# Group-normalised single-head spatial self-attention with output projection and residual

A Trainium2 kernel in raw Bass, and a series of changes to it. Each change is traced through the code, then its result is given.

A prologue multiplies the projection weights pairwise into `g` and `u`, folds the biases into small vectors, and normalises the first image. Each of the 16 images then runs 32 tensor-engine units through the three PSUM banks of `ring` (transformed keys, scores of both halves, values) and accumulates the attention output in the four banks of `av`. The large operands are kept as a high and a low FP32R part, so each of their products is three matmuls. The scalar engine writes most high parts and the exponentials, the vector engine writes most low parts, tile reductions, scaling and the residual, GpSimd reduces across partitions and writes low parts of `h`, and the sync engine moves data by DMA. Ordering between engines is by explicit semaphores; in the image loop the awaited counts grow with the image index.

## The inputs

The reference program's inputs, by name, type and shape:

~~~text
x: float32 [16, 512, 32, 32]
L0_conv_gn_w: float32 [512]
L0_conv_gn_b: float32 [512]
L0_conv_qkv_w: float32 [1536, 512]
L0_conv_qkv_b: float32 [1536]
L0_conv_out_w: float32 [512, 512]
L0_conv_out_b: float32 [512]
~~~

## The kernel

This version passes the check below.

~~~python
from contextlib import ExitStack
import numpy as np
import concourse.bass as bass
from concourse import mybir
FP32 = mybir.dt.float32
FP32R = mybir.dt.float32r
BF16 = mybir.dt.bfloat16
ALU = mybir.AluOpType
ACT = mybir.ActivationFunctionType
AX = mybir.AxisListType
P = 128
B, C, H, W = 16, 512, 32, 32
N = H * W
GROUPS = 32
EPS = 1e-5
SCALE = 1.0 / float(C) ** 0.5
CT = C // P
MT = N // P
HALF = 512
NB = N // HALF
RING = 3
UNITS = NB * CT + MT + NB * MT
DMA = 16
T0 = 0
S0 = T0 + NB * CT
V0 = S0 + MT
S1 = V0 + MT
SCORES = (S0, S1)
BQ, BK, BV, GW, GB, BO = (CT * i for i in range(6))
def attention_kernel(nc, x, wq, wk, wv, wo_t, cols, block_avg, out):
    x_v = x.rearrange("b (k p) n -> b p k n", p=P)
    out_v = out.rearrange("b (k p) n -> b p k n", p=P)
    w_v = [[w.rearrange("(k p) n -> p k n", p=P) for w in pair] for pair in ((wk, wq), (wv, wo_t))]
    ctx = ExitStack()
    with ctx:
        def sb(name, shape, dt=FP32):
            return ctx.enter_context(nc.sbuf_tensor(name, shape, dt))
        def ps(name, shape):
            return ctx.enter_context(nc.psum_tensor(name, shape, FP32))
        def sem(name):
            return ctx.enter_context(nc.semaphore(name))
        xs = sb("xs", [P, 2, CT, N])
        h_hi, h_lo = (sb(f"h_{s}", [P, CT, N], FP32R) for s in ("hi", "lo"))
        t_hi, t_lo = (sb(f"t_{s}", [P, CT, N], FP32R) for s in ("hi", "lo"))
        v_hi, v_lo = (sb(f"v_{s}", [P, MT, C], FP32R) for s in ("hi", "lo"))
        p_hi, p_lo = (sb(f"p_{s}", [P, MT, HALF], FP32R) for s in ("hi", "lo"))
        g_hi, g_lo = (sb(f"g_{s}", [P, CT, C], FP32R) for s in ("hi", "lo"))
        u_hi, u_lo = (sb(f"u_{s}", [P, CT, C], FP32R) for s in ("hi", "lo"))
        stage = sb("stage", [P, MT + 1, HALF])
        colpart = sb("colpart", [P, HALF])
        colall = sb("colall", [P, HALF])
        inv = sb("inv", [P, HALF])
        scaled = sb("scaled", [P, 2, HALF])
        col = sb("col", [P, 6 * CT])
        avg = sb("avg", [P, P])
        ones, ones_bf = sb("ones", [P, 1]), sb("ones_bf", [P, 1], BF16)
        stats = sb("stats", [P, CT, NB, 6])
        mv = sb("mv", [P, CT, 2])
        gmean, dmean, spread, veps, rstd, h_scale, shift, h_bias, minus_half = (
            sb(n, [P, CT]) for n in ("gmean", "dmean", "spread", "veps", "rstd", "h_scale", "shift", "h_bias",
                                     "minus_half"))
        keybias = sb("keybias", [P, MT])
        t_bias, k_dir, out_bias = (sb(n, [P, CT]) for n in ("t_bias", "k_dir", "out_bias"))
        bb, bb_sum, bqk = sb("bb", [P, CT]), sb("bb_sum", [P, 1]), sb("bqk", [P, 1])
        ring = ps("ring", [P, RING, HALF])
        av = ps("av", [P, CT, HALF])
        small = ps("small", [P, HALF])
        ps_keybias = small[:, 0:MT]
        ps_mean, ps_var, ps_kd, ps_tb, ps_ob = (small[:, c:c + CT] for c in (16, 24, 32, 40, 48))
        raw = xs[:, 1, :, :].rearrange("p k n -> p (k n)").rearrange("p (k w n) -> p k w n", k=CT, w=2)
        w_hi, w_lo = (p_hi, v_hi), (p_lo, v_lo)
        product_hi, product_lo = (g_hi, u_hi), (g_lo, u_lo)
        product_bank = ([ring[:, 0, :], ring[:, 1, :], ring[:, 2, :], av[:, 0, :]],
                        [av[:, 1, :], av[:, 2, :], av[:, 3, :], av[:, 0, :]])
        product_order = (3, 0, 1, 2)
        h_full = [stage[:, 2 * q:2 * q + 2, :].rearrange("p a n -> p (a n)") for q in range(2)]
        first_full = h_full + [xs[:, 1, 0, :], xs[:, 1, 1, :]]
        h_dot = stage[:, 4:6, :].rearrange("p a n -> p (a n)")
        dot_part = [stage[:, 6 + i, :].bitcast(BF16) for i in range(3)]
        weighted = [scaled[:, 0, :], scaled[:, 1, :], inv[:, :]]
        scaled_at = [scaled[:, 0, :], scaled[:, 1, :], colpart[:, :]]
        s_col = sem("cols_loaded")
        s_w = [[sem(f"weights{w}_loaded{k}") for k in range(CT)] for w in range(2)]
        s_first = [sem(f"first_image_loaded{k}") for k in range(CT)]
        s_x = [sem(f"x_loaded{i}") for i in range(2)]
        s_stored = [sem(f"stored{i}") for i in range(2)]
        s_ones = sem("ones_set")
        s_half = sem("minus_half_set")
        s_whi = sem("weights_hi_done")
        s_wlo = [sem(f"weights{w}_lo_done") for w in range(2)]
        s_weighted = [sem(f"rows_weighted{v}") for v in range(3)]
        s_chunk = sem("chunk_weighted")
        s_prod = sem("weight_product_done")
        s_prod_hi, s_prod_lo = sem("product_hi_done"), sem("product_lo_done")
        s_bb, s_bqk = sem("bias_dot_step"), sem("bias_dot_done")
        s_vec = sem("weight_vector_done")
        s_vec_sb = sem("weight_vectors_copied")
        s_unit = sem("unit_done")
        s_kb = sem("keybias_summed")
        s_kbc = sem("keybias_copied")
        s_mean, s_var = sem("group_mean_done"), sem("group_var_done")
        s_pused = sem("p_tile_used")
        s_bank = sem("av_bank_done")
        s_thi, s_tlo = sem("t_hi_done"), sem("t_lo_done")
        s_vhi, s_vlo = sem("v_hi_done"), sem("v_lo_done")
        s_copied = sem("scores_copied")
        s_sub = sem("max_subtracted")
        s_exp = sem("exp_done")
        s_phi, s_plo = sem("p_hi_done"), sem("p_lo_done")
        s_maxh, s_maxp = sem("max_first_tiles"), sem("max_by_partition")
        s_sumh, s_sump = sem("sum_first_tiles"), sem("sum_by_partition")
        s_maxall, s_sumall = sem("max_all"), sem("sum_all")
        s_inv = sem("inverse_done")
        s_scaled, s_result = sem("output_scaled"), sem("result_done")
        s_stats, s_aggr = sem("stats_done"), sem("channel_stats_done")
        s_norm = sem("norm_step")
        s_rstd = sem("rstd_done")
        s_hf, s_hhi, s_hlo = sem("h_full_done"), sem("h_hi_done"), sem("h_lo_done")
        s_hdot = sem("h_dot_step")
        s_dpart = [sem(f"dot_part{i}_done") for i in range(3)]
        s_drest = sem("dot_rest_done")
        s_carrier = sem("wait_carrier")
        NORM = 8
        def lone_wait(eng, sem, count):
            eng.wait_ge(sem, count)
            eng.sem_inc(s_carrier, 1)
        block = ctx.enter_context(nc.Block())
        @block.sync
        def _(sp):
            def load_weights(w, k):
                for i in range(2):
                    sp.dma_start(raw[:, k, i, :], w_v[w][i][:, k, :]).then_inc(s_w[w][k], DMA)
            load_weights(0, 0)
            sp.dma_start(col[:, :], cols).then_inc(s_col, DMA)
            sp.dma_start(avg[:, :], block_avg).then_inc(s_col, DMA)
            for k in range(1, CT):
                load_weights(0, k)
            for k in range(CT):
                sp.dma_start(xs[:, 0, k, :], x_v[0, :, k, :]).then_inc(s_first[k], DMA)
            for k in range(CT):
                sp.wait_ge(s_wlo[0], k + 1)
                sp.wait_ge(s_weighted[0], k + 1)
                sp.wait_ge(s_weighted[1], k + 1)
                load_weights(1, k)
            sp.wait_ge(s_wlo[1], CT)
            sp.wait_ge(s_weighted[2], CT)
            sp.wait_ge(s_hlo, CT)
            sp.wait_ge(s_hdot, CT)
            sp.dma_start(xs[:, 1, :, :], x_v[1]).then_inc(s_x[1], DMA)
            def image(b, par, load, last=False):
                for nb in range(NB):
                    if last and nb == NB - 1:
                        for c in range(CT):
                            sp.wait_ge(s_result, b * (2 * CT) + CT * nb + c + 1)
                            sp.dma_start(out_v[b, :, c, nb * HALF:(nb + 1) * HALF],
                                         xs[:, par, c, nb * HALF:(nb + 1) * HALF]).then_inc(s_stored[par], DMA)
                        continue
                    sp.wait_ge(s_result, b * (2 * CT) + CT * (nb + 1))
                    sp.dma_start(out_v[b, :, :, nb * HALF:(nb + 1) * HALF],
                                 xs[:, par, :, nb * HALF:(nb + 1) * HALF]).then_inc(s_stored[par], DMA)
                if load:
                    sp.wait_ge(s_stored[par], (b - par) * DMA + 2 * DMA)
                    sp.dma_start(xs[:, par, :, :], x_v[b + 2]).then_inc(s_x[par], DMA)
            with sp.Fori(0, B - 3, 2) as b:
                image(b, 0, True)
                image(b + 1, 1, True)
            image(B - 2, 0, False)
            image(B - 1, 1, False, last=True)
            sp.wait_ge(s_stored[0], B // 2 * 2 * DMA)
            sp.wait_ge(s_stored[1], (B // 2 * 2 - 1 + CT) * DMA)
        @block.tensor
        def _(pe):
            def three(ps_out, st_hi, st_lo, m_hi, m_lo, first, last):
                nc.tensor.matmul(ps_out, st_hi, m_hi, start=first, stop=False)
                nc.tensor.matmul(ps_out, st_hi, m_lo, start=False, stop=False)
                return nc.tensor.matmul(ps_out, st_lo, m_hi, start=False, stop=last)
            def unit(j, stat, mov):
                for k in range(CT):
                    a = three(ring[:, j % RING, :], *stat(k), *mov(k), k == 0, k == CT - 1)
                a.then_inc(s_unit, 1)
            def weight_product(w, k, during={}):
                pe.wait_ge(s_wlo[w], k + 1)
                for i in range(CT):
                    if i in during:
                        during[i]()
                    if w and k == 0 and i == CT - 1:
                        pe.wait_ge(s_prod_lo, 1)
                    cs = slice(i * P, (i + 1) * P)
                    a = three(product_bank[w][i], w_hi[w][:, 2 * k, cs], w_lo[w][:, 2 * k, cs],
                              w_hi[w][:, 2 * k + 1, :], w_lo[w][:, 2 * k + 1, :], k == 0, k == CT - 1)
                    if k == CT - 1:
                        a.then_inc(s_prod, 1)
            def weight_vector(v, dst):
                pe.wait_ge(s_weighted[v], CT)
                for i in range(CT):
                    a = nc.tensor.matmul(dst[:, i:i + 1], weighted[v][:, i * P:(i + 1) * P], ones[:, :],
                                         start=True, stop=True)
                a.then_inc(s_vec, 1)
            def group_mean(n):
                pe.wait_ge(s_aggr, n * CT + CT)
                nc.tensor.matmul(ps_mean, avg[:, :], mv[:, :, 0], start=True, stop=True).then_inc(s_mean, 1)
            def group_var(n):
                pe.wait_ge(s_norm, n * NORM + 4)
                nc.tensor.matmul(ps_var, avg[:, :], spread[:, :], start=True, stop=True).then_inc(s_var, 1)
            for k in range(CT):
                weight_product(0, k)
            pe.wait_ge(s_ones, 2)
            weight_vector(0, ps_kd)
            weight_vector(1, ps_tb)
            def first_mean():
                pe.wait_ge(s_vec_sb, 2)
                pe.wait_ge(s_col, 2 * DMA)
                group_mean(0)
            weight_product(1, 0, {1: first_mean, 3: lambda: group_var(0)})
            weight_product(1, 1)
            weight_product(1, 2)
            pe.wait_ge(s_norm, 5)
            weight_vector(2, ps_ob)
            weight_product(1, 3)
            pe.wait_ge(s_vec_sb, 3)
            pe.wait_ge(s_prod_lo, CT)
            def output_half(b, nb, during={}):
                for m in range(MT):
                    if m in during:
                        during[m]()
                    pe.wait_ge(s_plo, b * (2 * MT) + MT * nb + m + 1)
                    for c in range(CT):
                        if nb == 1 and m == 0:
                            pe.wait_ge(s_scaled, b * (2 * CT) + c + 1)
                        cs = slice(c * P, (c + 1) * P)
                        a = three(av[:, c, :], v_hi[:, m, cs], v_lo[:, m, cs], p_hi[:, m, :], p_lo[:, m, :],
                                  m == 0, m == MT - 1)
                        if m == MT - 1:
                            a.then_inc(s_bank, 1)
                    if nb == 0 and m < MT - 1:
                        a.then_inc(s_pused, 1)
            def image(b, more):
                pe.wait_ge(s_hlo, b * CT + CT)
                for j in range(NB * CT):
                    half, i = j // CT, j % CT
                    if j >= RING:
                        pe.wait_ge(s_tlo, b * 8 + j - RING + 1)
                    unit(T0 + j,
                         lambda k: (g_hi[:, k, i * P:(i + 1) * P], g_lo[:, k, i * P:(i + 1) * P]),
                         lambda k: (h_hi[:, k, half * HALF:(half + 1) * HALF],
                                    h_lo[:, k, half * HALF:(half + 1) * HALF]))
                    if j == CT + 1:
                        for part in range(3):
                            pe.wait_ge(s_dpart[part], b + 1)
                        for m in range(MT):
                            for part in range(3):
                                a = nc.tensor.matmul(ps_keybias[:, m:m + 1], dot_part[part][:, m * P:(m + 1) * P],
                                                     ones_bf[:, :], start=part == 0, stop=part == 2)
                        a.then_inc(s_kb, 1)
                def scores(nb):
                    for m in range(MT):
                        j = SCORES[nb] + m
                        if nb == 0 and m in (0, CT):
                            pe.wait_ge(s_tlo, b * 8 + m + CT)
                        if nb == 0 and m < RING:
                            pe.wait_ge(s_tlo, b * 8 + 8 - RING + m + 1)
                        elif nb == 1 and m < RING:
                            pe.wait_ge(s_vlo, b * 8 + 8 - RING + m + 1)
                        else:
                            pe.wait_ge(s_copied, b * (2 * MT) + MT * nb + m - RING + 1)
                        unit(j,
                             lambda k: (t_hi[:, k, m * P:(m + 1) * P], t_lo[:, k, m * P:(m + 1) * P]),
                             lambda k: (h_hi[:, k, nb * HALF:(nb + 1) * HALF],
                                        h_lo[:, k, nb * HALF:(nb + 1) * HALF]))
                scores(0)
                pe.wait_ge(s_prod_lo, 2 * CT)
                for m in range(MT):
                    if m < RING:
                        pe.wait_ge(s_copied, b * (2 * MT) + MT - RING + m + 1)
                    else:
                        pe.wait_ge(s_vlo, b * 8 + m - RING + 1)
                    unit(V0 + m,
                         lambda k: (h_hi[:, k, m * P:(m + 1) * P], h_lo[:, k, m * P:(m + 1) * P]),
                         lambda k: (u_hi[:, k, :], u_lo[:, k, :]))
                scores(1)
                pe.wait_ge(s_vlo, b * 8 + 8)
                output_half(b, 0, {2: lambda: group_mean(b + 1), 4: lambda: group_var(b + 1)} if more else {})
                output_half(b, 1)
            with pe.Fori(0, B - 1) as b:
                image(b, True)
            image(B - 1, False)
        @block.scalar
        def _(act):
            def part_hi(out, ps_in, bias=0.0):
                return nc.scalar.activation(out, ps_in, ACT.Identity, bias=bias)
            def weight_part(w, k):
                act.wait_ge(s_w[w][k], 2 * DMA)
                nc.scalar.activation(w_hi[w][:, 2 * k:2 * k + 2, :], raw[:, k, :, :], ACT.Copy).then_inc(s_whi, 1)
            def product_part(w, i):
                act.wait_ge(s_prod, w * CT + i + 1)
                part_hi(product_hi[w][:, i, :], product_bank[w][i]).then_inc(s_prod_hi, 1)
            def normed(n, par, k):
                if k == 0:
                    act.wait_ge(s_norm, n * NORM + NORM)
                    act.wait_ge(s_sumh, n * 2)
                    act.wait_ge(s_plo, n * (2 * MT) - MT // 2)
                elif k >= 2:
                    act.wait_ge(s_hlo, n * CT + k - 1)
                    act.wait_ge(s_hdot, n * CT + k - 1)
                for out, done in ((h_full[k % 2], s_hf), (h_hi[:, k, :], s_hhi)):
                    nc.scalar.activation(out, xs[:, par, k, :], ACT.Identity, bias=h_bias[:, k:k + 1],
                                         scale=h_scale[:, k:k + 1]).then_inc(done, 1)
            for k in range(CT):
                weight_part(0, k)
            weight_part(1, 0)
            product_part(0, product_order[0])
            weight_part(1, 1)
            for i in product_order[1:]:
                product_part(0, i)
            weight_part(1, 2)
            weight_part(1, 3)
            act.wait_ge(s_norm, NORM)
            for k in range(CT):
                if k >= 2:
                    act.wait_ge(s_wlo[1], k - 1)
                    act.wait_ge(s_weighted[2], k - 1)
                nc.scalar.activation(first_full[k], xs[:, 0, k, :], ACT.Identity, bias=h_bias[:, k:k + 1],
                                     scale=h_scale[:, k:k + 1]).then_inc(s_hf, 1)
            act.wait_ge(s_hf, CT)
            act.wait_ge(s_hhi, CT - 1)
            nc.scalar.activation(h_hi[:, CT - 1, :], first_full[CT - 1], ACT.Copy).then_inc(s_hhi, 1)
            for i in product_order:
                product_part(1, i)
            act.wait_ge(s_vec_sb, 2)
            act.wait_ge(s_bqk, 1)
            def copy_scores(b, nb):
                for m in range(MT):
                    act.wait_ge(s_unit, b * UNITS + SCORES[nb] + m + 1)
                    if nb == 1 and m in (0, MT // 2):
                        act.wait_ge(s_plo, b * (2 * MT) + m + MT // 2)
                        act.wait_ge(s_sumh if m == 0 else s_sump, b * 2 + 1)
                    nc.scalar.activation(stage[:, m, :], ring[:, (SCORES[nb] + m) % RING, :], ACT.Identity,
                                         bias=keybias[:, m:m + 1]).then_inc(s_copied, 1)
            def exponential(b, nb, m):
                act.wait_ge(s_sub, b * (2 * MT) + MT * nb + m + 1)
                nc.scalar.activation(stage[:, m, :], stage[:, m, :], ACT.Exp, scale=SCALE).then_inc(s_exp, 1)
            def p_part(b, nb, m):
                act.wait_ge(s_exp, b * (2 * MT) + MT * nb + m + 1)
                if nb == 1:
                    if m < MT - 1:
                        act.wait_ge(s_pused, b * (MT - 1) + m + 1)
                    else:
                        act.wait_ge(s_bank, b * (2 * CT) + CT)
                nc.scalar.activation(p_hi[:, m, :], stage[:, m, :], ACT.Copy).then_inc(s_phi, 1)
            def v_part(b, m):
                act.wait_ge(s_unit, b * UNITS + V0 + m + 1)
                part_hi(v_hi[:, m, :], ring[:, (V0 + m) % RING, :]).then_inc(s_vhi, 1)
            def image(b, par, more):
                for j in range(NB * CT):
                    half, i = j // CT, j % CT
                    act.wait_ge(s_unit, b * UNITS + T0 + j + 1)
                    part_hi(t_hi[:, i, half * HALF:(half + 1) * HALF], ring[:, (T0 + j) % RING, :],
                            t_bias[:, i:i + 1]).then_inc(s_thi, 1)
                    if j == 0:
                        act.wait_ge(s_hdot, b * CT + CT)
                        nc.scalar.activation(dot_part[0], h_dot, ACT.Copy).then_inc(s_dpart[0], 1)
                    if j == 2:
                        act.wait_ge(s_drest, b + 1)
                        nc.scalar.activation(dot_part[1], h_dot, ACT.Copy).then_inc(s_dpart[1], 1)
                act.wait_ge(s_kb, b + 1)
                nc.scalar.activation(keybias[:, :], ps_keybias, ACT.Identity, bias=bqk[:, :]).then_inc(s_kbc, 1)
                act.wait_ge(s_kbc, b + 1)
                copy_scores(b, 0)
                for m in range(2):
                    v_part(b, m)
                for m in range(MT):
                    exponential(b, 0, m)
                    if m + 2 < MT:
                        v_part(b, m + 2)
                    p_part(b, 0, m)
                copy_scores(b, 1)
                exponential(b, 1, 0)
                for m in range(MT):
                    if m + 1 < MT:
                        exponential(b, 1, m + 1)
                    p_part(b, 1, m)
                if more:
                    for k in range(CT):
                        normed(b + 1, 1 - par, k)
            with act.Fori(0, B - 3, 2) as b:
                image(b, 0, True)
                image(b + 1, 1, True)
            image(B - 2, 0, True)
            image(B - 1, 1, False)
        @block.gpsimd
        def _(pool):
            nc.gpsimd.memset(minus_half[:, :], -0.5).then_inc(s_half, 1)
            pool.wait_ge(s_half, 1)
            pool.wait_ge(s_bb, 2)
            nc.gpsimd.partition_all_reduce(bqk[:, :], bb_sum[:, :], P, bass.bass_isa.ReduceOp.add).then_inc(s_bqk, 1)
            def inverse_deviation(n):
                pool.wait_ge(s_norm, n * NORM + 5)
                nc.gpsimd.tensor_tensor(rstd[:, :], veps[:, :], minus_half[:, :], ALU.pow).then_inc(s_rstd, 1)
            def h_part(n, k, full):
                pool.wait_ge(s_hf, n * CT + k + 1)
                pool.wait_ge(s_hhi, n * CT + k + 1)
                nc.gpsimd.tensor_tensor(h_lo[:, k, :], full, h_hi[:, k, :].bitcast(FP32),
                                        ALU.subtract).then_inc(s_hlo, 1)
            def over_partitions(b, nb, op, ready, done):
                lone_wait(pool, ready, b * 2 + nb + 1)
                nc.gpsimd.partition_all_reduce(colall[:, :], colpart[:, :], P, op).then_inc(done, 1)
            pool.wait_ge(s_col, 2 * DMA)
            for k in range(CT):
                pool.wait_ge(s_w[0][k], 2 * DMA)
                rows, by = raw[:, k, 1, :], col[:, BK + k:BK + k + 1].to_broadcast([P, C])
                if k == 0:
                    nc.gpsimd.tensor_tensor(weighted[1], rows, by, ALU.mult).then_inc(s_weighted[1], 1)
                else:
                    pool.wait_ge(s_weighted[1], k)
                    nc.gpsimd.tensor_tensor(stage[:, MT, :], rows, by, ALU.mult).then_inc(s_chunk, 1)
                    pool.wait_ge(s_chunk, k)
                    nc.gpsimd.tensor_tensor(weighted[1], weighted[1], stage[:, MT, :],
                                            ALU.add).then_inc(s_weighted[1], 1)
            inverse_deviation(0)
            for k in (0, 2):
                h_part(0, k, first_full[k])
            def image(b, more):
                over_partitions(b, 0, bass.bass_isa.ReduceOp.max, s_maxp, s_maxall)
                over_partitions(b, 0, bass.bass_isa.ReduceOp.add, s_sump, s_sumall)
                over_partitions(b, 1, bass.bass_isa.ReduceOp.max, s_maxp, s_maxall)
                if more:
                    inverse_deviation(b + 1)
                    for k in range(CT):
                        h_part(b + 1, k, h_full[k % 2])
                over_partitions(b, 1, bass.bass_isa.ReduceOp.add, s_sump, s_sumall)
            with pool.Fori(0, B - 1) as b:
                image(b, True)
            image(B - 1, False)
        @block.vector
        def _(dve):
            nc.vector.memset(ones[:, :], 1.0).then_inc(s_ones, 1)
            nc.vector.memset(ones_bf[:, :], 1.0).then_inc(s_ones, 1)
            dve.wait_ge(s_col, 2 * DMA)
            nc.vector.tensor_tensor(bb[:, :], col[:, BQ:BQ + CT], col[:, BK:BK + CT], ALU.mult).then_inc(s_bb, 1)
            dve.wait_ge(s_bb, 1)
            nc.vector.tensor_reduce(bb_sum[:, :], bb[:, :], AX.X, ALU.add).then_inc(s_bb, 1)
            def weight_rest(w, k):
                dve.wait_ge(s_whi, w * CT + k + 1)
                nc.vector.tensor_tensor(w_lo[w][:, 2 * k:2 * k + 2, :], raw[:, k, :, :],
                                        w_hi[w][:, 2 * k:2 * k + 2, :].bitcast(FP32), ALU.subtract).then_inc(s_wlo[w], 1)
            def weighted_rows(v, w, side, bias, k):
                dve.wait_ge(s_w[w][k], 2 * DMA)
                rows, by = raw[:, k, side, :], col[:, bias + k:bias + k + 1]
                if k == 0:
                    a = nc.vector.tensor_scalar(weighted[v], rows, by, None, ALU.mult)
                else:
                    dve.wait_ge(s_weighted[v], k)
                    a = nc.vector.scalar_tensor_tensor(weighted[v], rows, by, weighted[v], ALU.mult, ALU.add)
                a.then_inc(s_weighted[v], 1)
            def product_rest(w, i):
                dve.wait_ge(s_prod_hi, w * CT + product_order.index(i) + 1)
                nc.vector.tensor_tensor(product_lo[w][:, i, :], product_bank[w][i],
                                        product_hi[w][:, i, :].bitcast(FP32), ALU.subtract).then_inc(s_prod_lo, 1)
            def channel_stats(n, par, loaded=None):
                if loaded is not None:
                    dve.wait_ge(s_x[par], loaded)
                for k in range(CT):
                    if loaded is None:
                        dve.wait_ge(s_first[k], DMA)
                    for s in range(NB):
                        nc.vector.bn_stats(stats[:, k, s, :],
                                           xs[:, par, k, s * HALF:(s + 1) * HALF]).then_inc(s_stats, 1)
                lone_wait(dve, s_stats, (n + 1) * (CT * NB))
                for k in range(CT):
                    nc.vector.bn_aggr(mv[:, k, :], stats[:, k, :, :].rearrange("p s e -> p (s e)")).then_inc(s_aggr, 1)
            def about_mean(n):
                at = n * NORM
                dve.wait_ge(s_mean, n + 1)
                nc.vector.tensor_copy(gmean[:, :], ps_mean).then_inc(s_norm, 1)
                nc.vector.tensor_tensor(dmean[:, :], ps_mean, mv[:, :, 0], ALU.subtract).then_inc(s_norm, 1)
                dve.wait_ge(s_norm, at + 2)
                nc.vector.tensor_tensor(shift[:, :], dmean[:, :], dmean[:, :], ALU.mult).then_inc(s_norm, 1)
                dve.wait_ge(s_norm, at + 3)
                nc.vector.tensor_tensor(spread[:, :], shift[:, :], mv[:, :, 1], ALU.add).then_inc(s_norm, 1)
            def variance(n):
                dve.wait_ge(s_var, n + 1)
                nc.vector.tensor_scalar(veps[:, :], ps_var, EPS, None, ALU.add).then_inc(s_norm, 1)
            def affine(n, step):
                if step == 0:
                    dve.wait_ge(s_rstd, n + 1)
                    a = nc.vector.tensor_tensor(h_scale[:, :], rstd[:, :], col[:, GW:GW + CT], ALU.mult)
                else:
                    dve.wait_ge(s_norm, n * NORM + 5 + step)
                    if step == 1:
                        a = nc.vector.tensor_tensor(shift[:, :], h_scale[:, :], gmean[:, :], ALU.mult)
                    else:
                        a = nc.vector.tensor_tensor(h_bias[:, :], col[:, GB:GB + CT], shift[:, :], ALU.subtract)
                a.then_inc(s_norm, 1)
            def dot_step(n, k, full):
                dve.wait_ge(s_hf, n * CT + k + 1)
                if k == 0:
                    nc.vector.tensor_scalar(h_dot, full, k_dir[:, 0:1], None, ALU.mult).then_inc(s_hdot, 1)
                else:
                    dve.wait_ge(s_hdot, n * CT + k)
                    nc.vector.scalar_tensor_tensor(h_dot, full, k_dir[:, k:k + 1], h_dot, ALU.mult,
                                                   ALU.add).then_inc(s_hdot, 1)
            def dot_rest(n):
                dve.wait_ge(s_dpart[0], n + 1)
                nc.vector.tensor_tensor(h_dot, h_dot, dot_part[0], ALU.subtract).then_inc(s_drest, 1)
            def dot_last(n):
                dve.wait_ge(s_dpart[1], n + 1)
                nc.vector.tensor_tensor(dot_part[2], h_dot, dot_part[1], ALU.subtract).then_inc(s_dpart[2], 1)
            for k in range(CT):
                weight_rest(0, k)
                weighted_rows(0, 0, 0, BQ, k)
            channel_stats(0, 0)
            weight_rest(1, 0)
            for k in range(2):
                weighted_rows(2, 1, 1, BV, k)
            dve.wait_ge(s_vec, 2)
            nc.vector.tensor_copy(k_dir[:, :], ps_kd).then_inc(s_vec_sb, 1)
            nc.vector.tensor_copy(t_bias[:, :], ps_tb).then_inc(s_vec_sb, 1)
            product_rest(0, product_order[0])
            dve.wait_ge(s_vec_sb, 2)
            about_mean(0)
            weight_rest(1, 1)
            variance(0)
            for k in range(2, CT):
                weighted_rows(2, 1, 1, BV, k)
            for step in range(3):
                affine(0, step)
            weight_rest(1, 2)
            def first_hi(k):
                dve.wait_ge(s_hf, k + 1)
                nc.vector.tensor_copy(h_hi[:, k, :], first_full[k]).then_inc(s_hhi, 1)
            def first_lo(k):
                dve.wait_ge(s_hhi, k + 1)
                nc.vector.tensor_tensor(h_lo[:, k, :], first_full[k], h_hi[:, k, :].bitcast(FP32),
                                        ALU.subtract).then_inc(s_hlo, 1)
            first_hi(0)
            product_rest(0, product_order[1])
            first_hi(1)
            weight_rest(1, 3)
            first_hi(2)
            first_lo(1)
            product_rest(0, product_order[2])
            product_rest(0, product_order[3])
            first_lo(3)
            dve.wait_ge(s_vec, 3)
            nc.vector.tensor_tensor(out_bias[:, :], ps_ob, col[:, BO:BO + CT], ALU.add).then_inc(s_vec_sb, 1)
            dve.wait_ge(s_vec_sb, 3)
            for k in range(CT):
                dot_step(0, k, first_full[k])
            for i in product_order:
                product_rest(1, i)
            def over_tiles(b, nb, first, op, ready, half_done, done):
                if first:
                    dve.wait_ge(ready, b * (2 * MT) + MT * nb + MT // 2)
                    nc.vector.tensor_reduce(stage[:, MT, :], stage[:, 0:MT // 2, :].rearrange("p s n -> p n s"),
                                            AX.X, op).then_inc(half_done, 1)
                else:
                    dve.wait_ge(ready, b * (2 * MT) + MT * (nb + 1))
                    dve.wait_ge(half_done, b * 2 + nb + 1)
                    nc.vector.tensor_reduce(colpart[:, :], stage[:, MT // 2:MT + 1, :].rearrange("p s n -> p n s"),
                                            AX.X, op).then_inc(done, 1)
            def key_max(b, nb, first):
                over_tiles(b, nb, first, ALU.max, s_copied, s_maxh, s_maxp)
            def key_sum(b, nb, first):
                over_tiles(b, nb, first, ALU.add, s_exp, s_sumh, s_sump)
            def subtract_max(b, nb, m):
                if m == 0:
                    dve.wait_ge(s_maxall, b * 2 + nb + 1)
                nc.vector.tensor_tensor(stage[:, m, :], stage[:, m, :], colall[:, :], ALU.subtract).then_inc(s_sub, 1)
            def p_rest(b, nb, m):
                dve.wait_ge(s_phi, b * (2 * MT) + MT * nb + m + 1)
                nc.vector.tensor_tensor(p_lo[:, m, :], stage[:, m, :], p_hi[:, m, :].bitcast(FP32),
                                        ALU.subtract).then_inc(s_plo, 1)
            def v_rest(b, m):
                dve.wait_ge(s_vhi, b * 8 + m + 1)
                nc.vector.tensor_tensor(v_lo[:, m, :], ring[:, (V0 + m) % RING, :], v_hi[:, m, :].bitcast(FP32),
                                        ALU.subtract).then_inc(s_vlo, 1)
            def inverse(b, nb):
                dve.wait_ge(s_sumall, b * 2 + nb + 1)
                nc.vector.reciprocal(inv[:, :], colall[:, :]).then_inc(s_inv, 1)
            def scale_output(b, nb, c):
                dve.wait_ge(s_inv, b * 2 + nb + 1)
                dve.wait_ge(s_bank, b * (2 * CT) + CT * nb + c + 1)
                if c == 3:
                    dve.wait_ge(s_result, b * (2 * CT) + CT * nb + 1)
                nc.vector.tensor_tensor(scaled_at[c % 3], av[:, c, :], inv[:, :], ALU.mult).then_inc(s_scaled, 1)
            def add_input(b, par, nb, c):
                dve.wait_ge(s_scaled, b * (2 * CT) + CT * nb + c + 1)
                here = xs[:, par, c, nb * HALF:(nb + 1) * HALF]
                nc.vector.scalar_tensor_tensor(here, scaled_at[c % 3], out_bias[:, c:c + 1], here, ALU.add,
                                               ALU.add).then_inc(s_result, 1)
            def image(b, par, more):
                for j in range(NB * CT):
                    half, i = j // CT, j % CT
                    here = slice(half * HALF, (half + 1) * HALF)
                    dve.wait_ge(s_thi, b * 8 + j + 1)
                    nc.vector.scalar_tensor_tensor(t_lo[:, i, here], ring[:, (T0 + j) % RING, :], t_bias[:, i:i + 1],
                                                   t_hi[:, i, here].bitcast(FP32), ALU.add,
                                                   ALU.subtract).then_inc(s_tlo, 1)
                    if j == 1:
                        dot_rest(b)
                    if j == 3:
                        dot_last(b)
                key_max(b, 0, True)
                key_max(b, 0, False)
                for m in range(2):
                    v_rest(b, m)
                for m in range(MT):
                    subtract_max(b, 0, m)
                    if m >= 1:
                        p_rest(b, 0, m - 1)
                    if m + 2 < MT:
                        v_rest(b, m + 2)
                    if m == MT // 2:
                        key_sum(b, 0, True)
                p_rest(b, 0, MT - 1)
                key_sum(b, 0, False)
                dve.wait_ge(s_sump, b * 2 + 1)
                key_max(b, 1, True)
                inverse(b, 0)
                if more:
                    channel_stats(b + 1, 1 - par, (b - par) * (DMA // 2) + DMA)
                key_max(b, 1, False)
                if more:
                    about_mean(b + 1)
                subtract_max(b, 1, 0)
                subtract_max(b, 1, 1)
                for m in range(2, MT):
                    subtract_max(b, 1, m)
                    if more and m >= MT - 2:
                        affine(b + 1, 2 * (m - MT + 2))
                    if m < MT - 1:
                        p_rest(b, 1, m - 2)
                    if more and m == MT - 2:
                        affine(b + 1, 1)
                    if more and m == 4:
                        variance(b + 1)
                key_sum(b, 1, True)
                for c in range(3):
                    scale_output(b, 0, c)
                add_input(b, par, 0, 0)
                scale_output(b, 0, 3)
                add_input(b, par, 0, 1)
                add_input(b, par, 0, 2)
                p_rest(b, 1, MT - 3)
                dve.wait_ge(s_result, b * (2 * CT) + 3)
                key_sum(b, 1, False)
                if more:
                    dve.wait_ge(s_sump, b * 2 + 2)
                    dve.wait_ge(s_plo, b * (2 * MT) + 2 * MT - 2)
                    dot_step(b + 1, 0, h_full[0])
                    dot_step(b + 1, 1, h_full[1])
                p_rest(b, 1, MT - 2)
                p_rest(b, 1, MT - 1)
                add_input(b, par, 0, 3)
                if more:
                    dot_step(b + 1, 2, h_full[0])
                    dot_step(b + 1, 3, h_full[1])
                inverse(b, 1)
                if more:
                    for c in range(3):
                        scale_output(b, 1, c)
                    add_input(b, par, 1, 0)
                    scale_output(b, 1, 3)
                    for c in range(1, CT):
                        add_input(b, par, 1, c)
                else:
                    for c in range(CT):
                        scale_output(b, 1, c)
                        add_input(b, par, 1, c)
            with dve.Fori(0, B - 3, 2) as b:
                image(b, 0, True)
                image(b + 1, 1, True)
            image(B - 2, 0, True)
            image(B - 1, 1, False)
def kernel(x, L0_conv_gn_w, L0_conv_gn_b, L0_conv_qkv_w, L0_conv_qkv_b, L0_conv_out_w, L0_conv_out_b):
    import concourse.bacc as bacc
    from concourse.bass_utils import run_bass_kernel_spmd
    rows = np.concatenate([np.asarray(a).reshape(-1, P) for a in
                           (L0_conv_qkv_b, L0_conv_gn_w, L0_conv_gn_b, L0_conv_out_b)])
    arrays = {
        "x_in": np.ascontiguousarray(x).reshape(B, C, N),
        "wq": np.ascontiguousarray(L0_conv_qkv_w[0:C]),
        "wk": np.ascontiguousarray(L0_conv_qkv_w[C:2 * C]),
        "wv": np.ascontiguousarray(L0_conv_qkv_w[2 * C:3 * C]),
        "wo_t": np.ascontiguousarray(np.asarray(L0_conv_out_w).T),
        "cols": np.ascontiguousarray(rows.T),
        "block_avg": np.kron(np.eye(P * GROUPS // C), np.full((C // GROUPS,) * 2, GROUPS / C)).astype(np.float32),
    }
    nc = bacc.Bacc("TRN2", target_bir_lowering=False, num_devices=1, dynamic_dma_scratch_size=1024)
    ins = [nc.dram_tensor(n, a.shape, mybir.dt.from_np(a.dtype), kind="ExternalInput").ap() for n, a in arrays.items()]
    out = nc.dram_tensor("out", (B, C, N), FP32, kind="ExternalOutput").ap()
    attention_kernel(nc, *ins, out)
    r = run_bass_kernel_spmd(nc, [arrays], core_ids=[0])
    return r.results[0]["out"].reshape(B, C, H, W)
~~~

## The check

Each version is built for the chip and then run in the instruction-level simulator with its race detector on. The run must end, and the outputs must be finite and agree with the reference within bounds. A version can fail by a data race (a PSUM bank conflict among them), a semaphore race, a deadlock, NaN or inf, wrong values, a read of memory that it has not written, or a refusal by the build. The simulator fills memory that was never written with NaN and refuses most reads of bytes that still belong to an earlier tile.

## Change 1, to the kernel above

~~~diff
--- before.py
+++ after.py
@@ -89,7 +89,7 @@
         s_whi = sem("weights_hi_done")
         s_wlo = [sem(f"weights{w}_lo_done") for w in range(2)]
         s_weighted = [sem(f"rows_weighted{v}") for v in range(3)]
-        s_chunk = sem("chunk_weighted")
+        s_chunk = [None] + [sem(f"chunk_weighted{v}") for v in (1, 2)]
         s_prod = sem("weight_product_done")
         s_prod_hi, s_prod_lo = sem("product_hi_done"), sem("product_lo_done")
         s_bb, s_bqk = sem("bias_dot_step"), sem("bias_dot_done")
@@ -404,19 +404,25 @@
             def over_partitions(b, nb, op, ready, done):
                 lone_wait(pool, ready, b * 2 + nb + 1)
                 nc.gpsimd.partition_all_reduce(colall[:, :], colpart[:, :], P, op).then_inc(done, 1)
+            def weighted_rows(v, w, side, bias, k):
+                pool.wait_ge(s_w[w][k], 2 * DMA)
+                rows, by = raw[:, k, side, :], col[:, bias + k:bias + k + 1].to_broadcast([P, C])
+                if k == 0:
+                    nc.gpsimd.tensor_tensor(weighted[v], rows, by, ALU.mult).then_inc(s_weighted[v], 1)
+                else:
+                    chunk = stage[:, MT, :]
+                    pool.wait_ge(s_weighted[v], k)
+                    nc.gpsimd.tensor_tensor(chunk, rows, by, ALU.mult).then_inc(s_chunk[v], 1)
+                    pool.wait_ge(s_chunk[v], k)
+                    nc.gpsimd.tensor_tensor(weighted[v], weighted[v], chunk, ALU.add).then_inc(s_weighted[v], 1)
             pool.wait_ge(s_col, 2 * DMA)
             for k in range(CT):
-                pool.wait_ge(s_w[0][k], 2 * DMA)
-                rows, by = raw[:, k, 1, :], col[:, BK + k:BK + k + 1].to_broadcast([P, C])
-                if k == 0:
-                    nc.gpsimd.tensor_tensor(weighted[1], rows, by, ALU.mult).then_inc(s_weighted[1], 1)
-                else:
-                    pool.wait_ge(s_weighted[1], k)
-                    nc.gpsimd.tensor_tensor(stage[:, MT, :], rows, by, ALU.mult).then_inc(s_chunk, 1)
-                    pool.wait_ge(s_chunk, k)
-                    nc.gpsimd.tensor_tensor(weighted[1], weighted[1], stage[:, MT, :],
-                                            ALU.add).then_inc(s_weighted[1], 1)
+                weighted_rows(1, 0, 1, BK, k)
+            pool.wait_ge(s_weighted[1], CT)
+            for k in range(CT - 1):
+                weighted_rows(2, 1, 1, BV, k)
             inverse_deviation(0)
+            weighted_rows(2, 1, 1, BV, CT - 1)
             for k in (0, 2):
                 h_part(0, k, first_full[k])
             def image(b, more):
@@ -443,15 +449,15 @@
                 dve.wait_ge(s_whi, w * CT + k + 1)
                 nc.vector.tensor_tensor(w_lo[w][:, 2 * k:2 * k + 2, :], raw[:, k, :, :],
                                         w_hi[w][:, 2 * k:2 * k + 2, :].bitcast(FP32), ALU.subtract).then_inc(s_wlo[w], 1)
-            def weighted_rows(v, w, side, bias, k):
-                dve.wait_ge(s_w[w][k], 2 * DMA)
-                rows, by = raw[:, k, side, :], col[:, bias + k:bias + k + 1]
+            def weighted_rows(k):
+                dve.wait_ge(s_w[0][k], 2 * DMA)
+                rows, by = raw[:, k, 0, :], col[:, BQ + k:BQ + k + 1]
                 if k == 0:
-                    a = nc.vector.tensor_scalar(weighted[v], rows, by, None, ALU.mult)
+                    a = nc.vector.tensor_scalar(weighted[0], rows, by, None, ALU.mult)
                 else:
-                    dve.wait_ge(s_weighted[v], k)
-                    a = nc.vector.scalar_tensor_tensor(weighted[v], rows, by, weighted[v], ALU.mult, ALU.add)
-                a.then_inc(s_weighted[v], 1)
+                    dve.wait_ge(s_weighted[0], k)
+                    a = nc.vector.scalar_tensor_tensor(weighted[0], rows, by, weighted[0], ALU.mult, ALU.add)
+                a.then_inc(s_weighted[0], 1)
             def product_rest(w, i):
                 dve.wait_ge(s_prod_hi, w * CT + product_order.index(i) + 1)
                 nc.vector.tensor_tensor(product_lo[w][:, i, :], product_bank[w][i],
@@ -507,11 +513,9 @@
                 nc.vector.tensor_tensor(dot_part[2], h_dot, dot_part[1], ALU.subtract).then_inc(s_dpart[2], 1)
             for k in range(CT):
                 weight_rest(0, k)
-                weighted_rows(0, 0, 0, BQ, k)
+                weighted_rows(k)
             channel_stats(0, 0)
             weight_rest(1, 0)
-            for k in range(2):
-                weighted_rows(2, 1, 1, BV, k)
             dve.wait_ge(s_vec, 2)
             nc.vector.tensor_copy(k_dir[:, :], ps_kd).then_inc(s_vec_sb, 1)
             nc.vector.tensor_copy(t_bias[:, :], ps_tb).then_inc(s_vec_sb, 1)
@@ -520,11 +524,9 @@
             about_mean(0)
             weight_rest(1, 1)
             variance(0)
-            for k in range(2, CT):
-                weighted_rows(2, 1, 1, BV, k)
+            weight_rest(1, 2)
             for step in range(3):
                 affine(0, step)
-            weight_rest(1, 2)
             def first_hi(k):
                 dve.wait_ge(s_hf, k + 1)
                 nc.vector.tensor_copy(h_hi[:, k, :], first_full[k]).then_inc(s_hhi, 1)
@@ -532,8 +534,9 @@
                 dve.wait_ge(s_hhi, k + 1)
                 nc.vector.tensor_tensor(h_lo[:, k, :], first_full[k], h_hi[:, k, :].bitcast(FP32),
                                         ALU.subtract).then_inc(s_hlo, 1)
+            product_rest(0, product_order[1])
             first_hi(0)
-            product_rest(0, product_order[1])
+            product_rest(0, product_order[2])
             first_hi(1)
             weight_rest(1, 3)
             first_hi(2)
~~~

The change moves the bias-weighted row sums for `weighted[2]` from the vector engine to GpSimd, splits `s_chunk` in two, and reorders the vector prologue, calling `product_rest(0, product_order[2])` before `first_hi(1)` as well as after `first_lo(1)`. Two things are to be checked: whether every `s_prod_lo` wait still covers the `g_lo` and `u_lo` slices read after it, and whether `stage[:, MT, :]` has one user at a time.

`product_order` is `(3, 0, 1, 2)`, so `s_prod_lo` counts `g_lo` slices 3, 0, 1, 1 again and 2, then `u_lo` slices 3, 0, 1, 2: nine. The wait for 1 still means slice 3. The wait for `CT` lacks slice 2, but `pe.wait_ge(s_hlo, b * CT + CT)` needs `first_lo(3)`, queued behind `product_rest(0, product_order[3])`; the Trainium skill's page "PSUM — Partial Sum Buffer" makes the vector queue strictly FIFO. The wait for `2 * CT` lacks `u_lo` slice 2, but the tensor engine has by then waited for `s_tlo`, incremented behind all four `product_rest(1, i)`. The repeated slice 1 follows `first_lo(1)`, whose wait for two `s_hhi` counts covers the first write. `ring[:, 1, :]` is rewritten only after the `s_hlo` wait.

In `stage[:, MT, :]` each product waits for `s_weighted[v]` at k, the preceding step, and each sum for its own `s_chunk[v]`. `pool.wait_ge(s_weighted[1], CT)` separates the two vectors. The next user, `dot_last`, comes after `dve.wait_ge(s_vec, 3)`, which follows `s_weighted[2]` reaching 4. Each moment has one user.

Verdict: it passes the check.

Result: the version passed the check.

## Change 2, on top of change 1

~~~diff
--- before.py
+++ after.py
@@ -534,14 +534,12 @@
                 dve.wait_ge(s_hhi, k + 1)
                 nc.vector.tensor_tensor(h_lo[:, k, :], first_full[k], h_hi[:, k, :].bitcast(FP32),
                                         ALU.subtract).then_inc(s_hlo, 1)
+            first_hi(0)
             product_rest(0, product_order[1])
-            first_hi(0)
-            product_rest(0, product_order[2])
             first_hi(1)
             weight_rest(1, 3)
             first_hi(2)
             first_lo(1)
-            product_rest(0, product_order[2])
             product_rest(0, product_order[3])
             first_lo(3)
             dve.wait_ge(s_vec, 3)
~~~

The change moves `first_hi(0)` ahead of `product_rest(0, product_order[1])` and deletes both calls of `product_rest(0, product_order[2])` from the vector prologue. Two things are to be checked: whether every slice of `g_lo` is written before the tensor engine's first units read it, and whether `s_prod_lo` reaches each count that the tensor engine waits for.

`product_rest(w, i)` is the only writer of `g_lo`, one slice per call. With `product_order = (3, 0, 1, 2)`, the remaining prologue calls with w = 0 use entries 0, 1 and 3, which are slices 3, 0 and 2. None of them names slice 1.

The tensor engine's `pe.wait_ge(s_prod_lo, CT)` needs 4. Three counts come from those calls and the fourth from `product_rest(1, i)` with i = 3, whose product the tensor engine finishes in `weight_product(1, 3)` ahead of this wait. The wait passes. `pe.wait_ge(s_hlo, b * CT + CT)` passes too, since all four `h_lo` slices are still written. The first unit then runs k = 0 to 3 with `g_lo[:, k, i * P:(i + 1) * P]` as stationary operand, and at k = 1 the third matmul of `three` reads memory that nothing wrote.

The total of `s_prod_lo` is 3 + 4 = 7, so `pe.wait_ge(s_prod_lo, 2 * CT)` could never pass. That second fault stands behind eight units and `scores(0)`, so the unwritten read is met first.

Verdict: it reads memory that it has not written, or goes out of bounds.

Result: the version read memory that it had not written, or went out of bounds.

~~~text
RuntimeError: Attempt to read data for sbuf tensor g_lo (id: 16) accessed memory that's uninitialized
~~~

## Change 3, on top of change 1

~~~diff
--- before.py
+++ after.py
@@ -78,7 +78,7 @@
         h_dot = stage[:, 4:6, :].rearrange("p a n -> p (a n)")
         dot_part = [stage[:, 6 + i, :].bitcast(BF16) for i in range(3)]
         weighted = [scaled[:, 0, :], scaled[:, 1, :], inv[:, :]]
-        scaled_at = [scaled[:, 0, :], scaled[:, 1, :], colpart[:, :]]
+        scaled_at = [scaled[:, 0, :], scaled[:, 1, :], colpart[:, :], colall[:, :]]
         s_col = sem("cols_loaded")
         s_w = [[sem(f"weights{w}_loaded{k}") for k in range(CT)] for w in range(2)]
         s_first = [sem(f"first_image_loaded{k}") for k in range(CT)]
@@ -219,20 +219,23 @@
             weight_product(1, 3)
             pe.wait_ge(s_vec_sb, 3)
             pe.wait_ge(s_prod_lo, CT)
-            def output_half(b, nb, during={}):
-                for m in range(MT):
-                    if m in during:
-                        during[m]()
-                    pe.wait_ge(s_plo, b * (2 * MT) + MT * nb + m + 1)
-                    for c in range(CT):
-                        if nb == 1 and m == 0:
-                            pe.wait_ge(s_scaled, b * (2 * CT) + c + 1)
-                        cs = slice(c * P, (c + 1) * P)
-                        a = three(av[:, c, :], v_hi[:, m, cs], v_lo[:, m, cs], p_hi[:, m, :], p_lo[:, m, :],
-                                  m == 0, m == MT - 1)
-                        if m == MT - 1:
-                            a.then_inc(s_bank, 1)
-                    if nb == 0 and m < MT - 1:
+            def output_half(b, nb, during={}, last=False):
+                ending = 3 if last else 0
+                steps = [(m, c) for m in range(MT - ending) for c in range(CT)]
+                steps += [(m, c) for c in range(CT) for m in range(MT - ending, MT)]
+                for m, c in steps:
+                    if c == 0:
+                        if m in during:
+                            during[m]()
+                        pe.wait_ge(s_plo, b * (2 * MT) + MT * nb + m + 1)
+                    if nb == 1 and m == 0:
+                        pe.wait_ge(s_scaled, b * (2 * CT) + c + 1)
+                    cs = slice(c * P, (c + 1) * P)
+                    a = three(av[:, c, :], v_hi[:, m, cs], v_lo[:, m, cs], p_hi[:, m, :], p_lo[:, m, :],
+                              m == 0, m == MT - 1)
+                    if m == MT - 1:
+                        a.then_inc(s_bank, 1)
+                    elif nb == 0 and c == CT - 1:
                         a.then_inc(s_pused, 1)
             def image(b, more):
                 pe.wait_ge(s_hlo, b * CT + CT)
@@ -280,7 +283,7 @@
                 scores(1)
                 pe.wait_ge(s_vlo, b * 8 + 8)
                 output_half(b, 0, {2: lambda: group_mean(b + 1), 4: lambda: group_var(b + 1)} if more else {})
-                output_half(b, 1)
+                output_half(b, 1, last=not more)
             with pe.Fori(0, B - 1) as b:
                 image(b, True)
             image(B - 1, False)
@@ -541,7 +544,6 @@
             weight_rest(1, 3)
             first_hi(2)
             first_lo(1)
-            product_rest(0, product_order[2])
             product_rest(0, product_order[3])
             first_lo(3)
             dve.wait_ge(s_vec, 3)
@@ -583,13 +585,13 @@
             def scale_output(b, nb, c):
                 dve.wait_ge(s_inv, b * 2 + nb + 1)
                 dve.wait_ge(s_bank, b * (2 * CT) + CT * nb + c + 1)
-                if c == 3:
-                    dve.wait_ge(s_result, b * (2 * CT) + CT * nb + 1)
-                nc.vector.tensor_tensor(scaled_at[c % 3], av[:, c, :], inv[:, :], ALU.mult).then_inc(s_scaled, 1)
+                if nb == 0 and c == 3:
+                    dve.wait_ge(s_sub, b * (2 * MT) + 2 * MT)
+                nc.vector.tensor_tensor(scaled_at[c], av[:, c, :], inv[:, :], ALU.mult).then_inc(s_scaled, 1)
             def add_input(b, par, nb, c):
                 dve.wait_ge(s_scaled, b * (2 * CT) + CT * nb + c + 1)
                 here = xs[:, par, c, nb * HALF:(nb + 1) * HALF]
-                nc.vector.scalar_tensor_tensor(here, scaled_at[c % 3], out_bias[:, c:c + 1], here, ALU.add,
+                nc.vector.scalar_tensor_tensor(here, scaled_at[c], out_bias[:, c:c + 1], here, ALU.add,
                                                ALU.add).then_inc(s_result, 1)
             def image(b, par, more):
                 for j in range(NB * CT):
@@ -638,14 +640,12 @@
                     if more and m == 4:
                         variance(b + 1)
                 key_sum(b, 1, True)
-                for c in range(3):
+                for c in range(CT):
                     scale_output(b, 0, c)
-                add_input(b, par, 0, 0)
-                scale_output(b, 0, 3)
-                add_input(b, par, 0, 1)
-                add_input(b, par, 0, 2)
+                for c in range(CT):
+                    add_input(b, par, 0, c)
                 p_rest(b, 1, MT - 3)
-                dve.wait_ge(s_result, b * (2 * CT) + 3)
+                dve.wait_ge(s_result, b * (2 * CT) + CT)
                 key_sum(b, 1, False)
                 if more:
                     dve.wait_ge(s_sump, b * 2 + 2)
@@ -654,17 +654,14 @@
                     dot_step(b + 1, 1, h_full[1])
                 p_rest(b, 1, MT - 2)
                 p_rest(b, 1, MT - 1)
-                add_input(b, par, 0, 3)
                 if more:
                     dot_step(b + 1, 2, h_full[0])
                     dot_step(b + 1, 3, h_full[1])
                 inverse(b, 1)
                 if more:
-                    for c in range(3):
+                    for c in range(CT):
                         scale_output(b, 1, c)
-                    add_input(b, par, 1, 0)
-                    scale_output(b, 1, 3)
-                    for c in range(1, CT):
+                    for c in range(CT):
                         add_input(b, par, 1, c)
                 else:
                     for c in range(CT):
~~~

The change adds `colall` as a fourth output buffer, regroups `scale_output` and `add_input`, runs the last image's final three key tiles bank by bank, and drops one `product_rest(0, product_order[2])` call. Two things are to be checked: whether `colall` is free of pending reads and writes at each handover between the vector engine and GpSimd, and whether every matmul in the reordered `output_half` follows the `s_plo` count it needs.

GpSimd writes `colall` only in `over_partitions`, after a `key_max` or `key_sum` count. The first half's eight `subtract_max` reads precede `key_sum(b, 0, False)`, and `inverse(b, 0)` precedes `key_max(b, 1, False)`. Before `scale_output(b, 0, 3)` writes, `dve.wait_ge(s_sub, b * (2 * MT) + 2 * MT)` counts all 16 subtractions. Its reader gives the fourth `s_result` of the image, and `dve.wait_ge(s_result, b * (2 * CT) + CT)` stands before the `key_sum(b, 1, False)` that releases the second sum. `scale_output(b, 1, 3)` waits for `s_inv`, so `inverse(b, 1)` has read that sum; its own reader is queued before the next image's `key_max`.

With `ending` 0, each m takes its `s_plo` wait at c = 0, ahead of the other banks. With `ending` 3, m = 0 to 4 do the same; then bank 0 waits for m = 5, 6 and 7 before banks 1 to 3 use them. `s_pused` keeps seven counts per image and `s_bank` four per half. `s_prod_lo` now counts `g_lo` slices 3, 0, 1, 2 once each, matching the wait for `CT`.

Verdict: it passes the check.

Result: the version passed the check.

## Change 4, on top of change 3

~~~diff
--- before.py
+++ after.py
@@ -585,8 +585,6 @@
             def scale_output(b, nb, c):
                 dve.wait_ge(s_inv, b * 2 + nb + 1)
                 dve.wait_ge(s_bank, b * (2 * CT) + CT * nb + c + 1)
-                if nb == 0 and c == 3:
-                    dve.wait_ge(s_sub, b * (2 * MT) + 2 * MT)
                 nc.vector.tensor_tensor(scaled_at[c], av[:, c, :], inv[:, :], ALU.mult).then_inc(s_scaled, 1)
             def add_input(b, par, nb, c):
                 dve.wait_ge(s_scaled, b * (2 * CT) + CT * nb + c + 1)
~~~

The change removes from `scale_output` the wait on `s_sub` that preceded the first half's write of `scaled_at[3]`, which is `colall`. Two things are to be checked: whether the GpSimd sum writes `colall` only after `add_input(b, par, 0, 3)` has read it, and whether every `subtract_max(b, 1, m)` is known to have read `colall` before `scale_output(b, 0, 3)` overwrites it.

GpSimd's second sum waits for `s_sump` at 2b + 2, which `key_sum(b, 1, False)` increments. That reduction is issued after `dve.wait_ge(s_result, b * (2 * CT) + CT)`, and the fourth count is `add_input(b, par, 0, 3)`. The first place holds.

`scale_output(b, 0, 3)` now waits for `s_inv` at 2b + 1 and `s_bank` at 8b + 4. The former is `inverse(b, 0)`, issued before any second-half subtraction; the latter is `output_half(b, 0)`, which needs `s_plo` only to 16b + 8. The waits through the scalar engine, on `s_phi` and `s_exp`, reach back to the subtraction with m = 5. The newest count waited for is `s_norm` in `affine(b + 1, 2)`, which proves `affine(b + 1, 1)`, queued directly ahead of `subtract_max(b, 1, 7)`.

So no wait proves that `subtract_max(b, 1, 7)` has read `colall` when the scaled output is written there, and the detector sees a data race. On a chip the strictly FIFO vector queue has five instructions in between, so the read is very likely over by then; the check's rule is broken all the same.

Verdict: it fails with a data race.

Result: the version failed with a data race.

~~~text
RaceCondition: Single-core race (core 0)
WRITE(colall) without proper synchronization with prior op READ(colall) which is DVE instruction #129, but this WRITE is only synchronized with DVE instructions through #128.
Prior Instruction I-3096 : DVE TensorTensor out=[dt.float32@stage_set+3584:[[4608, 128], [1, 512]]] in=[dt.float32@stage_set+3584:[[4608, 128], [1, 512]], dt.float32@colall_set:[[512, 128], [1, 512]]] op=AluOpType.subtract  update:S[max_subtracted]++1
Current Instruction I-3114 : DVE TensorTensor wait:S[av_bank_done]>=R[DVE_tmp_2919] out=[dt.float32@colall_set:[[512, 128], [1, 512]]] in=[dt.float32@av_set+1536:[[2048, 128], [1, 512]], dt.float32@inv_set:[[512, 128], [1, 512]]] op=AluOpType.mult  update:S[output_scaled]++1
~~~

## Change 5, on top of change 3

~~~diff
--- before.py
+++ after.py
@@ -654,14 +654,17 @@
                     dot_step(b + 1, 1, h_full[1])
                 p_rest(b, 1, MT - 2)
                 p_rest(b, 1, MT - 1)
+                add_input(b, par, 0, 3)
                 if more:
                     dot_step(b + 1, 2, h_full[0])
                     dot_step(b + 1, 3, h_full[1])
                 inverse(b, 1)
                 if more:
-                    for c in range(CT):
+                    for c in range(3):
                         scale_output(b, 1, c)
-                    for c in range(CT):
+                    add_input(b, par, 1, 0)
+                    scale_output(b, 1, 3)
+                    for c in range(1, CT):
                         add_input(b, par, 1, c)
                 else:
                     for c in range(CT):
~~~

The change inserts `add_input(b, par, 0, 3)` after the last `p_rest` and, for all but the final image, moves `add_input(b, par, 1, 0)` ahead of `scale_output(b, 1, 3)`. Two things are to be checked: whether `colall` holds the scaled output of bank 3 whenever `add_input(b, par, 0, 3)` reads it, and whether each slice of `xs` is updated once, with `s_result` counting exactly that.

`scale_output(b, 0, 3)` fills `colall` and the `for c in range(CT)` loop's `add_input` reads it. `key_sum(b, 1, False)` then releases GpSimd's sum into `colall`, and the vector engine waits for `s_sumall` only in `inverse(b, 1)`, after the added call. That read is unordered too, but its fault is met later. The sum is queued behind `h_part` for k = 3, which needs two 1024-column activations issued after `dot_step(b + 1, 1, h_full[1])`; only two 512-column subtractions separate that step from the added call.

In the first image the loop's four `add_input` calls already bring `s_result` to 4. There the sync engine starts the store that reads `xs[:, par, :, nb * HALF:(nb + 1) * HALF]` for nb = 0, slice 3 included. The added call waits only for `s_scaled` at 8b + 4, long met, and writes `xs[:, par, 3, 0:512]` again with no wait for `s_stored[par]`. The DMA may still be reading those bytes: a data race in the first image. `s_result` also gains nine counts per image where the stores expect eight.

Verdict: it fails with a data race.

Result: the version failed with a data race.

~~~text
RaceCondition: Single-core race (core 0)
WRITE(xs) without proper synchronization with prior op READ(xs) that updates stored0 to 16, but this WRITE only waited on stored0 >= 0. The prior op is SDMA packets on HWDGE queue of SP (qSPDynamicHW) engines 0,1,2,3,4,5,6,7,8,9,10,11,12,13,14,15 (#23 on engine 0).
Prior Instruction I-105 :  SP DMACopy out=[dt.float32@out_set:R[SP_tmp_103][[1024, 128], [131072, 4], [1, 512]], R64[SP_bcreg1_lo:SP_bcreg1_hi]] in=[dt.float32@xs_set:[[8192, 128], [1024, 4], [1, 512]], R64[SP_bcreg1_lo:SP_bcreg1_hi]] queue=qSPDynamicHW mode=Copy oob_is_err=True cce_op=AluOpType.bypass single_packet=False ant_dge_precooked=True  update:S[stored0]+=16
[cut]
~~~
